# A change to a kernel

A Trainium2 kernel in raw Bass. Each change is traced through the code before it is run; then its result is given, and at the end why.

## The inputs

From the reference program:

~~~python
kernel_name = 'mk_lm_tower_d2_tok_ids256_r4_2b14bd'
~~~

The reference program's inputs, by name, type and shape:

~~~text
x: int32 [16, 1024]
itok_BS_0_255: int32 [16, 1024]
itok_BS_0_511: int32 [16, 1024]
itok_BS_0_127: int32 [16, 1024]
itok_BS_0_63: int32 [16, 1024]
itok_BS_0_3: int32 [16, 1024]
L0_tok_E_et: float32 [64, 16]
L0_tok_E_fc: float32 [64, 16]
L0_tok_E_sc: float32 [128, 16]
L0_tok_E_of: float32 [128, 16]
L0_tok_E_tt: float32 [64, 16]
L0_tok_E_rc: float32 [4, 16]
L0_tok_W: float32 [64, 96]
L0_tok_b: float32 [64]
L0_tok_gamma: float32 [64]
L0_tok_beta: float32 [64]
L0_attn_Wq: float32 [64, 64]
L0_attn_Wkv: float32 [128, 64]
L0_attn_Wproj: float32 [64, 64]
L0_attn_bproj: float32 [64]
L0_ffn_W1: float32 [64, 256]
L0_ffn_b1: float32 [256]
L0_ffn_Wg: float32 [256, 8]
L0_ffn_bg: float32 [8]
L0_ffn_Wd: float32 [8, 256, 64]
L0_ffn_bd: float32 [8, 64]
L1_attn_WQ: float32 [64, 512]
L1_attn_WK: float32 [64, 512]
L1_attn_WV: float32 [64, 512]
L1_attn_Wout: float32 [512, 64]
L1_attn_bout: float32 [64]
L1_ffn_hl_w: float32 [4, 16, 64]
L1_ffn_hl_b: float32 [4, 16]
L1_ffn_wq: float32 [4, 4, 16, 16]
L1_ffn_wk: float32 [4, 16, 16]
L1_ffn_wv: float32 [4, 16, 16]
L1_ffn_gate_w: float32 [4, 4, 64]
L1_ffn_gate_b: float32 [4, 4]
L1_ffn_ln_g: float32 [16]
L1_ffn_ln_b: float32 [16]
L1_ffn_fc1_w: float32 [16, 16]
L1_ffn_fc1_b: float32 [16]
L1_ffn_fc2_w: float32 [16, 16]
L1_ffn_fc2_b: float32 [16]
L1_ffn_fnorm_g: float32 [16]
L1_ffn_fnorm_b: float32 [16]
L1_ffn_fgate_w: float32 [4, 64]
~~~

## The kernel

This version passes the check below. Parts that the changes do not touch are left out, as marked.

~~~python
from contextlib import ExitStack
import numpy as np
import concourse.bass as bass
from concourse import mybir
F32 = mybir.dt.float32
BF16 = mybir.dt.bfloat16
FP16 = mybir.dt.float16
I32 = mybir.dt.int32
ACT = mybir.ActivationFunctionType
ALU = mybir.AluOpType
X = mybir.AxisListType.X
XY = mybir.AxisListType.XY
ds = bass.ds
P = 128
S = 1024
# ... lines 16 to 21 left out
NH, NE, D = 4, 4, 16
# ... lines 23 to 30 left out
def load_weights(k, nc, a):
# ... lines 32 to 75 left out
    k.part = sb("part", [P, 4], F32)
# ... lines 77 to 142 left out
    for n in range(NH):
        at = slice(n * D, n * D + D)
# ... lines 145 to 164 left out
def constants(k, nc):
    c = k.sem("const")
    with nc.Block() as block:
        @block.gpsimd
        def _(pool):
# ... lines 170 to 175 left out
            def cut(t, x, v, size=1):
                link(pool.affine_select(out=t, in_=t, pattern=[[0, size]], compare_op=ALU.is_gt, fill=v,
                                        base=x, channel_multiplier=-1))
            link(pool.memset(k.ident[:], 0.0))
            link(pool.affine_select(out=k.ident[:], in_=k.ident[:], pattern=[[-1, P]], compare_op=ALU.not_equal,
                                    fill=1.0, base=0, channel_multiplier=1))
# ... lines 182 to 188 left out
            link(pool.affine_select(out=k.mask_q[:], in_=k.mask_q[:], pattern=[[-1, P]], compare_op=ALU.is_ge,
                                    fill=BIG, base=0, channel_multiplier=1))
            link(pool.memset(k.mask_k[:], 0.0))
            link(pool.affine_select(out=k.mask_k[:], in_=k.mask_k[:], pattern=[[1, P]], compare_op=ALU.is_ge,
                                    fill=BIG, base=0, channel_multiplier=-1))
            b8 = k.blk8[:].rearrange("p (h d) -> p h d", h=HEADS)
            link(pool.memset(k.blk8[:], 1.0))
            link(pool.affine_select(out=b8, in_=b8, pattern=[[-8, HEADS], [0, 8]], compare_op=ALU.is_ge,
                                    fill=0.0, base=0, channel_multiplier=1))
            link(pool.affine_select(out=b8, in_=b8, pattern=[[8, HEADS], [0, 8]], compare_op=ALU.is_ge,
                                    fill=0.0, base=7, channel_multiplier=-1))
            link(pool.memset(k.sel[:], 0.0))
            for view, pattern, base in (
# ... lines 202 to 204 left out
            ):
                link(pool.affine_select(out=view, in_=view, pattern=pattern, compare_op=ALU.not_equal,
                                        fill=1.0, base=base, channel_multiplier=1))
            link(pool.iota(k.vint[:], pattern=[[0, 1]], base=0, channel_multiplier=1))
# ... lines 209 to 212 left out
            link(pool.iota(k.ranki[:], pattern=[[-1, EXPERTS]], base=EXPERTS, channel_multiplier=0))
            link(pool.tensor_copy(k.rank[:], k.ranki[:]))
            link(pool.memset(k.part[:], 0.0))
            link(pool.memset(k.part[64:128, 0:1], 1.0))
            link(pool.memset(k.part[96:128, 1:2], 1.0))
            for x, v in ((16, 1.0), (32, 0.0), (48, 1.0), (64, 0.0), (80, 1.0), (96, 0.0)):
                cut(k.part[:, 2:3], x, v)
            for x, v in ((48, 1.0), (64, 0.0)):
                cut(k.part[:, 3:4], x, v)
            link(pool.memset(k.gq[:], 0.0))
            link(pool.memset(k.gk[:], 0.0))
PREPARE = (
# ... lines 225 to 229 left out
    + [f"{w}_{x}" for w in ("wq", "wkv", "wp", "fk", "fv", "fc1", "fc2", "fg", "hl") for x in ("turn", "out")]
# ... lines 231 to 237 left out
def prepare(k, nc):
    step = k.sem("step")
    ps = k.bank
    def at(eng, name):
        i = PREPARE.index(name)
        if i:
            eng.wait_ge(step, i)
    with nc.Block() as block:
        @block.tensor
        def _(pe):
            def mm(name, out, lhsT, rhs):
                at(pe, name)
                pe.matmul(out, lhsT=lhsT, rhs=rhs, start=True, stop=True).then_inc(step, 1)
            def turn(name, out, in_):
                at(pe, name)
                n = in_.shape[0]
                pe.transpose(out, in_, k.ident[0:n, 0:n]).then_inc(step, 1)
            mm("abs_all", ps[0][0:C, 0:1], k.ones[0:C, 0:C], k.wcol[:, 0:1])
            turn("weff_turn", ps[0][0:VR, 0:C], k.wtmp[:, 3])
            for j in range(4):
                turn(f"table_turn{j}", ps[0][0:VR, 0:P], k.eblk[:, j])
            for j in range(4):
                mm(f"table{j}", ps[0][:, 0:C], k.eblkT[:, j], k.weffT[:])
            turn("wq_turn", ps[0][0:C, 0:C], k.wqn[:])
            turn("wkv_turn", ps[0][0:C, 0:2 * C], k.wkvn[:])
            turn("wp_turn", ps[0][0:C, 0:C], k.wpn[:])
            turn("fk_turn", ps[0][0:D, 0:C], k.fk[:])
            turn("fv_turn", ps[0][0:D, 0:C], k.fv[:])
            turn("fc1_turn", ps[0][0:C, 0:C], k.fc[:, 0])
            turn("fc2_turn", ps[0][0:C, 0:C], k.fc[:, 1])
            turn("fg_turn", ps[0][0:C, 0:NH], k.fgn[:])
            turn("hl_turn", ps[0][0:C + 1, 0:C], k.hln[:])
            for h in range(HEADS):
                turn(f"av_turn{h}", ps[0][0:C, 0:C], k.av[:, h * C:(h + 1) * C])
# ... lines 272 to 275 left out
            mm_.then_inc(step, 1)
            for n in range(NH):
                turn(f"fq_turn{n}", ps[0][0:D, 0:C], k.fq[:, n])
# ... lines 279 to 283 left out
        def _(pool):
            at(pool, "max_all")
            pool.partition_all_reduce(k.amaxr[:], k.amax[:], P, bass.bass_isa.ReduceOp.max).then_inc(step, 1)
        @block.sync
        def _(sp):
# ... lines 289 to 291 left out
            sp.sem_inc(step, 1)
        @block.vector
        def _(dve):
            def ts(name, out, in0, s1, s2, op0, op1=ALU.bypass):
                at(dve, name)
                dve.tensor_scalar(out, in0, s1, s2, op0, op1).then_inc(step, 1)
            def tt(name, out, in0, in1, op):
                at(dve, name)
                dve.tensor_tensor(out, in0, in1, op).then_inc(step, 1)
            def copy(name, out, in_):
                at(dve, name)
                dve.tensor_copy(out, in_).then_inc(step, 1)
            def biggest(name, out, in_):
                at(dve, name)
                dve.tensor_reduce(out, in_, X, ALU.max, apply_absolute_value=True).then_inc(step, 1)
            w, t, col = k.w[:], k.wtmp, k.wcol
            at(dve, "abs_sum")
            dve.tensor_reduce(col[:, 0:1], w, X, ALU.add, apply_absolute_value=True).then_inc(step, 1)
# ... lines 310 to 312 left out
            dve.reciprocal(col[:, 3:4], col[:, 2:3]).then_inc(step, 1)
# ... lines 314 to 352 left out
            dve.reciprocal(k.ainv[:], k.amax[:]).then_inc(step, 1)
# ... lines 354 to 370 left out
            for n in range(NH):
# ... lines 372 to 378 left out
                dve.memset(k.gk[C:C + 1, n, 2, 0:2], 1.0).then_inc(step, 1)
                copy(f"gv_out{n}", k.gsv[:, C + n * D:C + (n + 1) * D], kk)
class Chain:
    def __init__(self, eng, sem, turn, steps):
        self.eng, self.sem, self.base, self.steps, self.n = eng, sem, turn * steps, steps, 0
    def __call__(self, ins):
        self.n += 1
        ins.then_inc(self.sem, 1)
        self.eng.wait_ge(self.sem, self.base + self.n)
    def mark(self, ins):
        self.n += 1
        ins.then_inc(self.sem, 1)
    def settle(self):
        self.eng.wait_ge(self.sem, self.base + self.n)
    def fill(self, eng):
        if self.n < self.steps:
            eng.sem_inc(self.sem, self.steps - self.n)
    def end(self):
        assert self.n == self.steps, (self.n, self.steps)
def passed(eng, seen, sem, value):
    eng.wait_ge(sem, value)
    eng.sem_inc(seen, 1)
# ... lines 401 to 404 left out
def normalize(dve, link, x, out, xc, sq, st, size, var_ready, std_ready, turn):
# ... lines 406 to 410 left out
    dve.wait_ge(std_ready, turn + 1)
    link(dve.reciprocal(st[:, 3], st[:, 2]))
    link(dve.tensor_tensor(out, xc, wide(st[:, 3], size), ALU.mult))
def root(act, st, eps, size, var_ready, std_ready, turn):
    act.wait_ge(var_ready, turn + 1)
    act.activation(st[:, 2], st[:, 1], ACT.Sqrt, bias=eps, scale=1.0 / size).then_inc(std_ready, 1)
def layer0(k, nc, a):
    NB = k.NB
    ps = k.bank
    with ExitStack() as ctx:
# ... lines 421 to 485 left out
        with nc.Block() as block:
            @block.sync
            def _(sp):
                with sp.Fori(0, NB) as b:
# ... lines 490 to 493 left out
            def _(pool):
                pool.memset(vx[:, :, C:C + 1], 1.0).then_inc(s.p, 1)
                with pool.Fori(0, NB) as b:
                    passed(pool, k.seen, s.ids_in, b * 96 + 96)
                    pool.tensor_copy(idsb[:], ids[:]).then_inc(s.ids_cast, 1)
            @block.scalar
            def _(act):
                with act.Fori(0, NB) as b:
# ... lines 502 to 526 left out
            def _(pe):
# ... lines 528 to 532 left out
                with pe.Fori(0, NB) as b:
# ... lines 534 to 548 left out
                    passed(pe, k.seen, s.h_ready, b * 3 + 1)
                    turn_tokens(C, s.turn_a)
                    passed(pe, k.seen, s.xT_ready, b * 2 + 2)
# ... lines 552 to 565 left out
                    passed(pe, k.seen, s.q_done, b + 1)
# ... lines 567 to 576 left out
                    passed(pe, k.seen, s.h_ready, b * 3 + 2)
# ... lines 578 to 600 left out
            def _(dve):
                dve.sem_inc(s.done, 1)
                with dve.Fori(0, NB) as b:
                    link = Chain(dve, s.d, b, DVE_STEPS)
# ... lines 605 to 686 left out
A_TASKS = (
# ... lines 688 to 694 left out
    (("row", 0),),
# ... lines 696 to 699 left out
NEXT = ("q", "k", "v", "max", "row")
NPB = 4
def attention1(k, nc):
    heads = k.NB * HEADS
    ps = k.bank
    assert A_N % len(A_BANKS) == 0
    with ExitStack() as ctx:
# ... lines 707 to 726 left out
        s.task = k.sem("a1_task")
# ... lines 728 to 733 left out
        D_STEPS = 8
        TAKEN = {t: j for j, t in enumerate(A_LIST)}
        def listed(slot):
            j = sum(len(x) for x in A_TASKS[:slot])
# ... lines 738 to 740 left out
        def pairs(eng, head, prologue):
            prologue()
            head(0, 0, True, False)
            head(1, 1, False, False)
            with eng.Fori(1, heads // 2 - 1) as i:
                head(0, i * 2, False, False)
                head(1, i * 2 + 1, False, False)
            head(0, heads - 2, False, False)
            head(1, heads - 1, False, True)
        with nc.Block() as block:
            @block.gpsimd
            def _(pool):
                def head(par, g, first, last):
                    pool.wait_ge(s.task, A_N * g + TAKEN["den", 0] + 1)
                    for kt in range(1, T):
                        pool.wait_ge(s.exp, T * g + kt + 1)
                        if kt >= 2:
                            pool.wait_ge(s.added, (T - 1) * g + kt - 1)
                        one = prob[:, 0] if kt == 1 else total[:, par]
                        pool.tensor_tensor(total[:, par], one, prob[:, kt % NPB], ALU.add).then_inc(s.added, 1)
                pairs(pool, head, lambda: None)
            @block.scalar
            def _(act):
                def split_q(par, n, j, c):
                    act.wait_ge(s.task, A_N * n + j + 1)
                    cols = slice(c * HALF, (c + 1) * HALF)
                    act.activation(qa[:, par, cols], ps[A_BANKS[j % 3]], ACT.Copy).then_inc(s.split, 1)
                    act.activation(qb[0:C, par, cols], ps[A_BANKS[j % 3]][0:C], ACT.Copy).then_inc(s.split, 1)
                def split_k(par, n, j, c):
                    act.wait_ge(s.task, A_N * n + j + 1)
# ... lines 771 to 778 left out
                def head(par, g, first, last):
                    for kt in range(T):
                        act.wait_ge(s.scores, T * g + kt + 1)
                        if kt >= NPB:
                            act.wait_ge(s.pv, T * g + kt - NPB + 1)
                            act.wait_ge(s.added, (T - 1) * g + max(1, kt - NPB))
                        elif not first:
                            act.wait_ge(s.pv, T * g + kt - NPB + 1)
                            act.wait_ge(s.added, (T - 1) * (g - 1) + kt + T - NPB)
                        act.activation(prob[:, kt % NPB], k.psum[:, 2 * (kt % 2):2 * (kt % 2) + 2].rearrange("p b n -> p (b n)"),
                                       ACT.Exp, scale=k.escale[:]).then_inc(s.exp, 1)
                        if kt in (0, 1) and not last:
                            for j, kind, c in listed(kt):
                                if kind == "q":
                                    split_q(1 - par, g + 1, j, c)
                                if kind == "k":
                                    split_k(1 - par, g + 1, j, c)
                        if kt == 0 and not first:
                            copy_out(1 - par, g - 1)
# ... lines 798 to 800 left out
                pairs(act, head, prologue)
                copy_out(1, heads - 1)
            @block.tensor
            def _(pe):
                def task(par, n, j, kind, c, skip=False):
                    bank = ps[A_BANKS[j % 3]]
                    if skip:
                        if not (isinstance(n, int) and A_N * n + j == 0):
                            pe.wait_ge(s.task, A_N * n + j)
                        pe.sem_inc(s.task, 1)
                        return
                    if not (isinstance(n, int) and n == 0 and j < 3):
# ... lines 813 to 833 left out
                    elif kind == "row":
# ... lines 835 to 846 left out
                    last.then_inc(s.task, 1)
                def prologue():
                    for slot in range(T):
                        for j, kind, c in listed(slot):
                            task(0, 0, j, kind, c, skip=kind not in NEXT)
                def score(par, g, kt, first):
# ... lines 853 to 856 left out
                    keys = slice(kt * P, (kt + 1) * P)
                    for half in range(2):
                        bank = ps[2 * (kt % 2) + half]
                        cols = slice(half * HALF, (half + 1) * HALF)
# ... lines 861 to 863 left out
                def values(par, g, kt):
                    pe.wait_ge(s.exp, T * g + kt + 1)
                    if kt == 0 and not (isinstance(g, int) and g == 0):
# ... lines 867 to 872 left out
                def head(par, g, first, last):
                    for kt in range(T):
                        score(par, g, kt, first)
                        tasks = listed(kt)
                        for j, kind, c in tasks[:2]:
                            task(1 - par, g + 1, j, kind, c, skip=not wanted(kind, g, first, last))
                        if kt:
                            values(par, g, kt - 1)
                        elif not first:
                            values(1 - par, g - 1, T - 1)
                        for j, kind, c in tasks[2:]:
                            task(1 - par, g + 1, j, kind, c, skip=not wanted(kind, g, first, last))
                pe.wait_ge(s.start, 1)
                pairs(pe, head, prologue)
                values(1, heads - 1, T - 1)
                for j, kind in ((0, "den"), (1, "out")):
                    task(1, heads + 1, j, kind, 0)
            @block.vector
            def _(dve):
                def task(par, n, j, kind, c, link, skip=False):
                    bank = ps[A_BANKS[j % 3]]
                    if skip:
                        if not (isinstance(n, int) and A_N * n + j == 0):
# ... lines 896 to 898 left out
                    dve.wait_ge(s.task, A_N * n + j + 1)
                    cols = slice(c * HALF, (c + 1) * HALF)
# ... lines 901 to 919 left out
                    elif kind == "row":
# ... lines 921 to 934 left out
                def tasks(par, n, skipped, steps):
                    for slot in range(T):
                        for j, kind, c in listed(slot):
                            task(par, n, j, kind, c, steps, skip=kind in skipped)
                def prologue():
                    link = Chain(dve, s.d, 0, D_STEPS)
                    tasks(0, 0, ("den", "out"), link)
                    link.fill(dve)
                def head(par, g, first, last):
                    link = Chain(dve, s.d, g + 1, D_STEPS)
                    skipped = (NEXT if last else ()) + (("den", "out") if first else ())
                    tasks(1 - par, g + 1, skipped, link)
                    link.fill(dve)
                for t in (kb,):
                    dve.memset(t[C:C + 2], MSPAN).then_inc(s.start, 1)
                pairs(dve, head, prologue)
                link = Chain(dve, s.d, heads + 1, D_STEPS)
                for j, kind in ((0, "den"), (1, "out")):
                    task(1, heads + 1, j, kind, 0, link)
F_UNITS = [(half, kt, pair) for half in range(2) for kt in range(4 * half + 4) for pair in range(2)]
F_PIECES = (
    ((0, 0, 128, 0), (2, 0, 384, 128)),
    ((1, 0, 256, 0), (5, 512, 256, 256)),
    ((3, 0, 512, 0),),
    ((4, 0, 512, 0),),
    ((4, 512, 128, 0), (6, 512, 384, 128)),
    ((5, 0, 512, 0),),
    ((6, 0, 512, 0),),
    ((7, 0, 512, 0),),
    ((7, 512, 512, 0),),
)
NV = len(F_PIECES)
# ... lines 967 to 981 stand in the diff
    for at, half in ((7, 1), (15, 0)):
        slots[at].append(("gate", half))
        slots[at + 2].append(("mix", half))
        slots[at + 4].append(("sum", half))
# ... lines 986 to 992 stand in the diff
        row = []
        for kind, c in slot:
            row.append((None if kind in BANKLESS else j, kind, c))
            j += kind not in BANKLESS
        out.append(row)
    return out, j
# ... lines 999 to 1007 stand in the diff
    units = len(F_UNITS)
    groups = units // 2
    with ExitStack() as ctx:
        def sb(name, shape, dt):
            return ctx.enter_context(nc.sbuf_tensor(name, shape, dt))
        hb = sb("f_hb", [P, T, C], F32)
        hT = sb("f_hT", [C + 1, S], F32)
        sv = sb("f_sv", [P, T, 2 * C], F32)
        vh = sb("f_vh", [P, 2, T, 32], F32)
        nz = sb("f_nz", [P, NH, T, D], F32)
        qf = sb("f_qf", [P, 2, NE, S], BF16)
        kf = sb("f_kf", [P, 2, S], BF16)
        p1 = sb("f_p1", [P, 2, HALF], BF16)
        r1 = sb("f_r1", [P, 2, HALF], F32)
        p2 = sb("f_p2", [P, 2, HALF], BF16)
        prob = sb("f_prob", [P, NPF, 2, HALF], F32)
        oc = sb("f_oc", [P, 2, HALF], F32)
        rs = sb("f_rs", [P, 2, 4 * NE], F32)
        o = sb("f_o", [P, 2, 4, NE, D], F32)
        prod = sb("f_prod", [P, 2, 4, NE, NE * D], F32)
# ... lines 1028 to 1032 left out
        mx = sb("f_mx", [P, T], F32)
        mm = sb("f_mm", [P, 2, T, 2], BF16)
        s = Parts()
        s.start = k.sem("f_start")
        s.tokens = k.sem("f_tokens")
        s.task = k.sem("f_task")
        s.taken = k.sem("f_taken")
        s.part1 = k.sem("f_part1")
        s.part2 = k.sem("f_part2")
        s.laid = k.sem("f_laid")
        s.scores = k.sem("f_scores")
        s.exp = k.sem("f_exp")
        s.pv = k.sem("f_pv")
        s.copied = k.sem("f_copied")
        s.maxima = k.sem("f_maxima")
        s.o_ready = k.sem("f_o_ready")
        s.prod_ready = k.sem("f_prod_ready")
        s.lg_ready = k.sem("f_lg_ready")
        s.eg_ready = k.sem("f_eg_ready")
        s.gs_ready = k.sem("f_gs_ready")
        s.mix_ready = k.sem("f_mix_ready")
        s.d = k.sem("f_d")
# ... lines 1055 to 1074 stand in the diff
        with nc.Block() as block:
            @block.gpsimd
            def _(pool):
                def piece(par, g, n):
                    count = PIECES * (g + 1) + n + 1
                    pool.wait_ge(s.part2, count)
                    dst = kf[:, 1 - par, (n % 2) * HALF:(n % 2 + 1) * HALF] if n < 2 else \
                        qf[:, 1 - par, (n - 2) // 2, (n % 2) * HALF:(n % 2 + 1) * HALF]
                    pool.tensor_tensor(dst, r1[:, n % 2], p2[:, n % 2], ALU.subtract).then_inc(s.laid, 1)
                def mixture(m, g, kind, c):
                    mo, go = (m, g) if c == 0 else ((m + 3) % 4, g - 1)
                    if kind == "out":
                        pool.wait_ge(s.o_ready, 2 * go + c + 1)
                        pool.tensor_tensor(
                            prod[:, c], o[:, c].rearrange("p t e d -> p t (e d)").unsqueeze(2)
                            .to_broadcast([P, 4, NE, NE * D]),
                            k.gatew[:, mo].unsqueeze(1).to_broadcast([P, 4, NE, NE * D]), ALU.mult)\
                            .then_inc(s.prod_ready, 1)
                    else:
                        pool.wait_ge(s.gs_ready, 2 * go + c + 1)
                        pool.tensor_tensor(
                            prod[:, c, :, 0].rearrange("p t (e d) -> p t e d", e=NE), o[:, c],
                            gs[:, c].unsqueeze(3).to_broadcast([P, 4, NE, D]), ALU.mult)\
                            .then_inc(s.mix_ready, 1)
                def run_list(m, at, g, first, last):
                    par = m % 2
                    for slot in lists[m][0]:
                        for j, kind, c in slot:
                            if left_out(kind, c, g, first, last):
                                continue
                            if kind in ("k", "q"):
                                piece(par, g, c if kind == "k" else 2 + c)
                            if kind in ("out", "mix"):
                                mixture(m, g, kind, c)
                def head(m, b, first, last):
                    run_list(m, base(m, b), b * NH + m, first, last)
                    if m == 1:
                        tokens(b + 1)
                def tokens(b):
# ... lines 1114 to 1120 stand in the diff
                for kind in ("out", "mix"):
                    mixture(0, NB * NH, kind, 1)
            @block.scalar
            def _(act):
                def run_slot(m, u, at, g, first, last):
                    def pieces(u):
                        return [(j, c if kind == "k" else 2 + c) for j, kind, c in lists[m][0][u]
                                if kind in ("k", "q") and not left_out(kind, c, g, first, last)]
                    for j, n in pieces(u - 1) if u else ():
                        side = 2 if n < 2 else 0
                        act.wait_ge(s.taken, at + j + 1)
                        if not (isinstance(g, int) and g < 0 and n < 2):
                            act.wait_ge(s.laid, PIECES * (g + 1) + n - 1)
                        act.activation(p2[:, n % 2], r1[:, n % 2], ACT.Copy, scale=k.part[:, side + 1:side + 2])\
                           .then_inc(s.part2, 1)
                    for j, n in pieces(u):
                        side = 2 if n < 2 else 0
                        act.wait_ge(s.task, at + j + 1)
                        act.activation(p1[:, n % 2], ps[A_BANKS[(at_static[m] + j) % 3]], ACT.Copy,
                                       scale=k.part[:, side:side + 1]).then_inc(s.part1, 1)
                def copy_out(g, half):
                    act.wait_ge(s.pv, groups * g + (4 if half == 0 else groups))
                    if not (isinstance(g, int) and g == 0):
                        act.wait_ge(s.o_ready, 2 * g + half - 1)
                    act.activation(oc[:, half], ps[6], ACT.Copy).then_inc(s.copied, 1)
                def gates(g, half):
                    act.wait_ge(s.lg_ready, 2 * g + half + 1)
                    act.activation(eg[:], lg[:], ACT.Exp).then_inc(s.eg_ready, 1)
                def run_list(m, at, g, first, last):
                    for u in range(units):
                        run_slot(m, u, at, g, first, last)
# ... lines 1152 to 1157 stand in the diff
                            act.wait_ge(s.pv, groups * g + (u - NPF) // 2 + 1)
# ... lines 1159 to 1180 stand in the diff
                    n = (m + 1) % NH
                    if skip:
                        if not (isinstance(at, int) and at + j == 0):
                            pe.wait_ge(s.task, at + j)
                        pe.sem_inc(s.task, 1)
                        return
                    if kind == "turn" and not (isinstance(at, int) and at + j < 3):
                        passed(pe, k.seen, s.taken, at + j - 2)
                    elif not (isinstance(at, int) and at + j < 3):
# ... lines 1190 to 1196 stand in the diff
                        if c == 0:
                            pe.wait_ge(s.taken, at + j)
                        for x, t in enumerate(range(3 * c, min(3 * c + 3, T))):
                            last = pe.matmul(bank[:, x * P:(x + 1) * P], lhsT=hT[:, t * P:(t + 1) * P], rhs=k.gsv[:],
                                             start=(x == 0), stop=True, skip_group_check=True)
                    elif kind in ("k", "q"):
                        cols = slice((c % 2) * HALF, (c % 2 + 1) * HALF)
                        w = k.gk[:, n] if kind == "k" else k.gq[:, n, c // 2]
                        last = pe.matmul(bank, lhsT=w.rearrange("i s d -> i (s d)"), rhs=hT[:, cols], start=True, stop=True)
                    elif kind == "max":
                        e, v = c // NV, c % NV
                        if v == 0:
                            pe.wait_ge(s.laid, PIECES * (g + 1) + 2 + 2 * e + 2)
                        for x, (qt, k0, nk, col) in enumerate(F_PIECES[v]):
                            diagonal = k0 + nk == (qt + 1) * P
                            last = pe.matmul(bank[:, col:col + nk], lhsT=qf[:, par, e, qt * P:(qt + 1) * P],
                                             rhs=kf[:, par, k0:k0 + nk], start=(x == 0), stop=not diagonal,
                                             skip_group_check=True)
                            if diagonal:
                                last = pe.matmul(bank[:, col + nk - P:col + nk], lhsT=k.identb[:], rhs=k.mask_q[:],
                                                 start=False, stop=True, skip_group_check=True)
                    elif kind == "row":
                        pe.wait_ge(s.maxima, NE * (g + 1) + c + 1)
                        for t in range(T):
                            last = pe.transpose(bank[32:34].bitcast(BF16)[:, t * P:(t + 1) * P], mm[:, c % 2, t], k.identb[:])
                    elif kind == "out":
                        gh = g if c == 0 else g - 1
                        pe.wait_ge(s.copied, 2 * gh + c + 1)
                        for t in range(4):
# ... lines 1226 to 1233 stand in the diff
                    for u in range(units):
                        run_slot(m, u, at, g, first, last)
                def score(m, g, u, first):
                    half, kt, pair = F_UNITS[u]
                    par = m % 2
                    if u >= 2 or not first:
                        pe.wait_ge(s.exp, units * g + u - 1)
                    off = max(0, kt * P - half * HALF)
                    q0 = half * HALF + off
                    for x in range(2):
                        e = 2 * pair + x
                        bank = ps[2 * (u % 2) + x]
                        diagonal = kt * P >= half * HALF
                        last = pe.matmul(bank[:, 0:HALF - off], lhsT=kf[:, par, kt * P:(kt + 1) * P],
                                         rhs=qf[:, par, e, q0:(half + 1) * HALF], start=True, stop=not diagonal,
                                         skip_group_check=True)
                        if diagonal:
                            last = pe.matmul(bank[:, 0:P], lhsT=k.identb[:], rhs=k.mask_k[:], start=False, stop=True,
                                             skip_group_check=True)
                    last.then_inc(s.scores, 1)
                def values(m, g, grp):
                    half, kt, _ = F_UNITS[2 * grp]
                    par = m % 2
                    off = max(0, kt * P - half * HALF)
                    pe.wait_ge(s.exp, units * g + 2 * grp + 2)
                    if kt == 0 and not (half == 0 and isinstance(g, int) and g == 0):
                        pe.wait_ge(s.copied, 2 * g + half)
                    for e in range(NE):
                        last = pe.matmul(ps[6][32 * e:32 * e + 32, off:HALF], lhsT=vh[:, par, kt],
                                         rhs=prob[:, (2 * grp + e // 2) % NPF, e % 2, 0:HALF - off],
                                         start=(kt == 0), stop=(kt == 4 * half + 3), skip_group_check=True)
                    last.then_inc(s.pv, 1)
                def head(m, b, first, last):
                    g = b * NH + m
# ... lines 1268 to 1275 stand in the diff
                            values(m, g, (u - 3) // 2)
                        run_slot(m, u, at, g, first, last, slice(1, None))
                heads(pe, run_list, head)
                values(1, NB * NH - 1, groups - 1)
# ... lines 1280 to 1286 stand in the diff
                    if skip:
                        if j is not None:
                            if not (isinstance(at, int) and at + j == 0):
                                dve.wait_ge(s.taken, at + j)
                            dve.sem_inc(s.taken, 1)
                        return
                    if j is not None:
                        bank = ps[A_BANKS[(at_static[m] + j) % 3]]
                        dve.wait_ge(s.task, at + j + 1)
                    mo, go = (m, g) if c == 0 else ((m + 3) % 4, g - 1)
                    if kind == "turn":
                        dve.tensor_copy(hT[0:C, c * HALF:(c + 1) * HALF], bank[0:C]).then_inc(s.taken, 1)
                    elif kind == "sv":
                        t0, t1 = 3 * c, min(3 * c + 3, T)
                        dve.tensor_copy(sv[:, t0:t1], bank[:, 0:(t1 - t0) * P].rearrange("p (t x) -> p t x", x=P))\
                           .then_inc(s.taken, 1)
                    elif kind in ("k", "q"):
                        x = c if kind == "k" else 2 + c
                        if kind == "k" and c == 0:
                            if n == 0:
                                dve.wait_ge(s.taken, at + j)
                            link(dve.tensor_scalar(nz[:, n], sv[:, :, n * D:(n + 1) * D], 0.0, None, ALU.not_equal))
                        if kind == "q" and c == 0:
                            link(dve.tensor_copy(vh[:, par, :, 0:D], sv[:, :, C + n * D:C + (n + 1) * D]))
                        dve.wait_ge(s.part1, PIECES * (g + 1) + x + 1)
                        if not (isinstance(g, int) and g < 0 and x < 2):
# ... lines 1313 to 1332 left out
                    elif kind == "row":
# ... lines 1334 to 1337 left out
                        o_c = o[:, c].rearrange("p t e d -> p (t e) d")
                        link(dve.tensor_tensor(o_c, all_[:, :, 0:D], wide(rs[:, c], D), ALU.mult))
                        link(dve.tensor_tensor(
                            o[:, c], o[:, c], nz[:, mo, 4 * c:4 * c + 4].unsqueeze(2).to_broadcast([P, 4, NE, D]), ALU.mult))
                        dve.sem_inc(s.o_ready, 1)
                        dve.sem_inc(s.taken, 1)
                    elif kind == "gate":
                        dve.wait_ge(s.prod_ready, 2 * go + c + 1)
                        link(dve.tensor_reduce(lg[:], prod[:, c], X, ALU.add))
                        link(dve.tensor_tensor(lg[:], lg[:], rows(k.gateb[:, mo], 4), ALU.add))
                        link(dve.tensor_reduce(gm[:, 0], lg[:], X, ALU.max))
                        dve.tensor_tensor(lg[:], lg[:], wide(gm[:, 0], NE), ALU.subtract).then_inc(s.lg_ready, 1)
                    elif kind == "mix":
                        dve.wait_ge(s.eg_ready, 2 * go + c + 1)
                        link(dve.tensor_reduce(gm[:, 1], eg[:], X, ALU.add))
                        link(dve.reciprocal(gm[:, 2], gm[:, 1]))
                        dve.tensor_tensor(gs[:, c], eg[:], wide(gm[:, 2], NE), ALU.mult).then_inc(s.gs_ready, 1)
                    elif kind == "sum":
                        dve.wait_ge(s.mix_ready, 2 * go + c + 1)
                        bo = go // NH
                        link(dve.tensor_reduce(k.mixed[:, ds(bo * T + 4 * c, 4), mo],
                                               prod[:, c, :, 0].rearrange("p t (e d) -> p t d e", e=NE), X, ALU.add))
                def run_list(m, at, g, first, last):
                    link = Chain(dve, s.d, g + 1, D_STEPS)
                    for u in range(units):
                        for j, kind, c in lists[m][0][u]:
                            task(m, at, j, kind, c, g, left_out(kind, c, g, first, last), link)
                    assert link.n <= D_STEPS, link.n
                    link.fill(dve)
                def head(m, b, first, last):
                    run_list(m, base(m, b), b * NH + m, first, last)
                dve.memset(hT[C:C + 1], 1.0).then_inc(s.start, 1)
                dve.memset(vh[:], 0.0).then_inc(s.start, 1)
                dve.wait_ge(s.start, 2)
                dve.memset(vh[:, :, :, D:D + 1], 1.0).then_inc(s.start, 2)
                heads(dve, run_list, head)
                link = Chain(dve, s.d, NB * NH + 1, D_STEPS)
                for j, kind in ((0, "out"), (None, "gate"), (None, "mix"), (None, "sum")):
                    task(0, base(0, NB), j, kind, 1, NB * NH, False, link)
def normalize1(k, nc):
    k.mixed = k.xa[:].bitcast(F32).rearrange("p (t n d) -> p t n d", n=NH, d=D)
    with ExitStack() as ctx:
        def sb(name, shape, dt):
            return ctx.enter_context(nc.sbuf_tensor(name, shape, dt))
        xc = sb("n_xc", [P, 2, T, C], F32)
        sq = sb("n_sq", [P, 2, T, C], F32)
        st = sb("n_st", [P, 2, 4, T], F32)
        d = k.sem("n_d")
        var, std = ([k.sem(f"n_{w}{j}") for j in range(2)] for w in ("var", "std"))
        with nc.Block() as block:
            @block.scalar
            def _(act):
                with act.Fori(0, k.NB // 2) as b:
                    for j in range(2):
                        root(act, st[:, j], k.eps_ln[:], C, var[j], std[j], b)
            @block.vector
            def _(dve):
                with dve.Fori(0, k.NB // 2) as b:
                    link = Chain(dve, d, b, 12)
                    for j in range(2):
# ... lines 1398 to 1431 left out
def finish1(k, nc, out):
    NB = k.NB
    ps = k.bank
    G = T * NH
    with ExitStack() as ctx:
# ... lines 1437 to 1472 left out
        with nc.Block() as block:
            @block.scalar
            def _(act):
                with act.Fori(0, NB) as b:
                    root(act, st, k.eps_ffn[:], D, var[0], std[0], b)
                    for j in range(2):
                        cols = slice(j * HALF, (j + 1) * HALF)
# ... lines 1480 to 1487 left out
            def _(pe):
                def turn(src, sig):
# ... lines 1490 to 1493 left out
                with pe.Fori(0, NB) as b:
                    passed(pe, k.seen, s.f_ready, b + 1)
                    turn(x, s.turned)
                    passed(pe, k.seen, s.h1_ready, 2 * b + 1)
# ... lines 1498 to 1500 left out
                    passed(pe, k.seen, s.h1_ready, 2 * b + 2)
# ... lines 1502 to 1505 left out
                    passed(pe, k.seen, s.h2_ready, b + 1)
# ... lines 1507 to 1509 left out
                    passed(pe, k.seen, s.o_ready, b + 1)
                    turn(x, s.turn_o)
# ... lines 1512 to 1517 left out
            def _(dve):
                with dve.Fori(0, NB) as b:
                    link = Chain(dve, s.d, b, DVE_STEPS)
# ... lines 1521 to 1560 left out
            def _(sp):
                with sp.Fori(0, NB) as b:
# ... lines 1563 to 1565 left out
                sp.wait_ge(s.stored, 16 * NB)
_INS = ["x", "itok_BS_0_255", "itok_BS_0_511", "itok_BS_0_127", "itok_BS_0_63", "itok_BS_0_3"]
def tower(nc, NB, stop=None, **t):
    k = Parts()
    k.NB = NB
# ... lines 1571 to 1573 left out
    with ExitStack() as ctx:
# ... lines 1575 to 1578 left out
        k.h = k.sb("h", [P, NB * T, C], F32)
        k.xa = k.sb("xa", [P, NB * S], FP16)
        k.seen = k.sem("seen")
# ... lines 1582 to 1605 left out
def kernel(**inputs):
# ... lines 1607 to 1616 left out
    NB = inputs["x"].shape[0]
    args["out"] = nc.dram_tensor("out_0_dram", (NB, S, C), _mybir.dt.float32, kind="ExternalOutput").ap()
    tower(nc, NB, **args)
    r = _run(nc, [arrays], core_ids=[0])
    return r.results[0]["out_0_dram"]
~~~

## The check

Each version is built for the chip and then run in the instruction-level simulator with its race detector on. The run must end, and the outputs must be finite and agree with the reference within bounds. A version can fail by a data race, a semaphore race, a deadlock, NaN or inf, wrong values, a read of memory that it has not written, or a refusal by the build. The simulator fills memory that was never written with NaN and refuses most reads of bytes that still belong to an earlier tile. The race detector takes semaphore waits and drains, with what follows from them, as order. Queue order serves between TensorE's matmuls and transposes, except in the row-tile case below; on another engine it does not order a compute instruction's write after an earlier compute instruction's read, whatever the distance. It also counts as data races, when nothing orders them, two engines on one PSUM bank and 32-partition quadrant, reads included; two matmuls from different row tiles of one tiling mode into one bank and quadrant; and two Pool instructions in which different Q7 cores both read or both write the same 16 partitions, the cores being counted from each operand's start partition. A wait on an engine's compute instruction covers its earlier compute instructions. Most reads of SBUF or PSUM bytes last written under another tensor's name are refused, padding included.

## Change 1, to the kernel above

~~~diff
--- before.py
+++ after.py
@@ -967,15 +967,16 @@
 def f_slots(sequence):
     slots = [[] for _ in F_UNITS]
     if sequence:
-        slots[0] += [("turn", 0), ("turn", 1), ("sv", 0), ("sv", 1), ("sv", 2)]
+        for at, step in ((16, ("turn", 0)), (17, ("turn", 1)), (19, ("sv", 0)), (20, ("sv", 1)), (21, ("sv", 2))):
+            slots[at].append(step)
     slots[0] += [("k", 0)]
     slots[1] += [("k", 1)]
     slots[4] += [("out", 1)]
     slots[12] += [("out", 0)]
     for e in range(NE):
         first = (2, 5, 9, 13)[e]
-        slots[first] += [("q", 2 * e)]
-        slots[first + 1] += [("q", 2 * e + 1)]
+        slots[first].insert(0, ("q", 2 * e))
+        slots[first + 1].insert(0, ("q", 2 * e + 1))
         for v in range(NV):
             slots[5 + (e * NV + v) * 17 // (NE * NV)].append(("max", e * NV + v))
         slots[(11, 15, 19, 23)[e]].append(("row", e))
@@ -986,7 +987,7 @@
     return slots
 NPF = 6
 BANKLESS = ("gate", "mix", "sum")
-NEXT_F = ("turn", "sv", "k", "q", "max", "row")
+NEXT_F = ("k", "q", "max", "row")
 def f_numbered(sequence):
     j, out = 0, []
     for slot in f_slots(sequence):
@@ -999,9 +1000,9 @@
 def feedforward1(k, nc):
     NB = k.NB
     ps = k.bank
-    lists = [f_numbered(m == NH - 1) for m in range(NH)]
+    lists = [f_numbered(m == NH - 2) for m in range(NH)]
     sizes = [n for _, n in lists]
-    TB, L3 = sum(sizes), sizes[3]
+    TB, BEFORE = sum(sizes), sizes[2] + sizes[3]
     assert TB % len(A_BANKS) == 0
     PIECES = 2 + 2 * NE
     number = [{(kind, c): j for slot in sl for j, kind, c in slot} for sl, _ in lists]
@@ -1055,20 +1056,23 @@
         assert units % NPF == 0
         D_STEPS = 44
         def base(m, b):
-            return TB * b + L3 + sum(sizes[:m])
+            return TB * b + BEFORE + sum(sizes[:m])
         def heads(eng, run_list, head):
-            run_list(3, 0, -1, False, False)
+            run_list(2, 0, -2, False, 0)
+            run_list(3, sizes[2], -1, False, 0)
             def sequence(b, first, last):
                 for m in range(NH):
-                    head(m, b, first and m == 0, last and m == NH - 1)
+                    head(m, b, first and m == 0, max(0, m + 3 - NH) if last else 0)
             sequence(0, True, False)
             if NB > 2:
                 with eng.Fori(1, NB - 1) as b:
                     sequence(b, False, False)
             sequence(NB - 1, False, True)
         def left_out(kind, c, g, first, last):
+            if kind in ("turn", "sv"):
+                return last > 0
             if kind in NEXT_F:
-                return last
+                return last == 2 or (isinstance(g, int) and g == -2)
             if isinstance(g, int) and g < 0:
                 return True
             return first and c == 1
@@ -1114,7 +1118,7 @@
                     if isinstance(b, int) and b == NB:
                         return
                     if not (isinstance(b, int) and b == 0):
-                        passed(pool, k.seen, s.task, TB * (b - 1) + 2)
+                        passed(pool, k.seen, s.task, base(0, b - 1))
                     pool.tensor_copy(hb[:], k.mixed[:, ds(b * T, T)].rearrange("p t n d -> p t (n d)")).then_inc(s.tokens, 1)
                 tokens(0)
                 heads(pool, run_list, head)
@@ -1152,6 +1156,7 @@
                 def head(m, b, first, last):
                     g = b * NH + m
                     for u, (half, kt, pair) in enumerate(F_UNITS):
+                        run_slot(m, u, base(m, b), g, first, last)
                         off = max(0, kt * P - half * HALF)
                         act.wait_ge(s.scores, units * g + u + 1)
                         if u >= NPF or not first:
@@ -1159,22 +1164,21 @@
                         act.activation(prob[:, u % NPF, :, 0:HALF - off],
                                        k.psum[:, 2 * (u % 2):2 * (u % 2) + 2, 0:HALF - off], ACT.Exp,
                                        scale=float(np.sqrt(D))).then_inc(s.exp, 1)
-                        run_slot(m, u, base(m, b), g, first, last)
-                        if u == 2 and not first:
+                        if u == 1 and not first:
                             copy_out(g - 1, 1)
-                        if u == 10:
+                        if u == 9:
                             copy_out(g, 0)
                         if u == 8 and not first:
                             gates(g - 1, 1)
                         if u == 16:
                             gates(g, 0)
-                at_static = [(L3 + sum(sizes[:m])) % 3 for m in range(NH)]
+                at_static = [(BEFORE + sum(sizes[:m])) % 3 for m in range(NH)]
                 heads(act, run_list, head)
                 copy_out(NB * NH - 1, 1)
                 gates(NB * NH - 1, 1)
             @block.tensor
             def _(pe):
-                at_static = [(L3 + sum(sizes[:m])) % 3 for m in range(NH)]
+                at_static = [(BEFORE + sum(sizes[:m])) % 3 for m in range(NH)]
                 def task(m, at, j, kind, c, g, skip):
                     bank = ps[A_BANKS[(at_static[m] + j) % 3]]
                     par = 1 - m % 2
@@ -1190,7 +1194,7 @@
                         pe.wait_ge(s.taken, at + j - 2)
                     if kind == "turn":
                         if c == 0:
-                            passed(pe, k.seen, s.tokens, (g + 1) // NH + 1)
+                            passed(pe, k.seen, s.tokens, (g + 2) // NH + 1)
                         for t in range(4):
                             last = pe.transpose(bank[0:C, t * P:(t + 1) * P], hb[:, 4 * c + t], k.ident[:])
                     elif kind == "sv":
@@ -1226,8 +1230,8 @@
                             last = pe.transpose(bank[:, t * P:(t + 1) * P], oc[:, c, t * P:(t + 1) * P], k.ident[:])
                     last.then_inc(s.task, 1)
                 def run_slot(m, u, at, g, first, last, part=slice(None)):
-                    for j, kind, c in lists[m][0][u][part]:
-                        if j is not None:
+                    for j, kind, c in [x for x in lists[m][0][u] if x[0] is not None][part]:
+                        if True:
                             task(m, at, j, kind, c, g, left_out(kind, c, g, first, last))
                 def run_list(m, at, g, first, last):
                     pe.wait_ge(s.start, 4)
@@ -1268,8 +1272,12 @@
                     at = base(m, b)
                     pe.wait_ge(s.taken, at)
                     for u in range(units):
+                        early = lists[m][0][u][:1] and lists[m][0][u][0][1] in ("k", "q")
+                        if early:
+                            run_slot(m, u, at, g, first, last, slice(0, 1))
                         score(m, g, u, first)
-                        run_slot(m, u, at, g, first, last, slice(0, 1))
+                        if not early:
+                            run_slot(m, u, at, g, first, last, slice(0, 1))
                         if u == 1 and not first:
                             values(1 - m % 2, g - 1, groups - 1)
                         if u % 2 == 1 and u > 1:
@@ -1280,7 +1288,7 @@
                 task(0, base(0, NB), 0, "out", 1, NB * NH, False)
             @block.vector
             def _(dve):
-                at_static = [(L3 + sum(sizes[:m])) % 3 for m in range(NH)]
+                at_static = [(BEFORE + sum(sizes[:m])) % 3 for m in range(NH)]
                 def task(m, at, j, kind, c, g, skip, link):
                     par = 1 - m % 2
                     n = (m + 1) % NH
~~~

### Trace

1. The hunks, in order.
- `f_slots`: "turn" goes to slots 16 and 17, and "sv" to slots 19, 20 and 21. q pieces are inserted at the front of their slots.
- `NEXT_F`: loses "turn" and "sv".
- `lists`: the sequence list becomes m=2. `BEFORE = sizes[2] + sizes[3]`.
- `base` and `heads`: a second prologue list runs with g=-2 at 0, then list 3 at `sizes[2]` with g=-1. `last` becomes 0, 1 or 2. `left_out` changes to match.
- Pool `tokens`: waits for `base(0, b - 1)` on `s.task` before writing `hb`.
- ACT: `run_slot` comes before the exp, and `copy_out` moves to u=1 and u=9. `at_static` is rebased on three engines.
- PE: the tokens count uses (g+2). `run_slot` filters bankless entries, and k/q tasks issue before `score`.

2. `hT` overwrite. List 2 (n=3) still reads `hT` for k in slots 0 and 1, and for q in slots 2, 3, 5, 6, 9, 10, 13 and 14. Does turn overwrite it too early? The DVE copy waits `s.task` for turn 0 in slot 16, a PE task issued after q7. The Trainium skill's TensorE page states that matmuls complete in program order, so the reads are done. Closed.

3. `sv` overwrite. Its readers in list 2 are nz at slot 0 and vh at slot 2, and the new write comes at slot 19. The new `sv` is first read by list 3's k0, where n == 0 gives `dve.wait_ge(s.taken, at + j)` with j=0. That value is all of list 2, sv included.

4. `hb` and tokens. For g=4b+2 PE waits tokens (4b+4)//4+1 = b+2, which `tokens(b + 1)` supplies after head m=1. For g=-2 the value is 1, supplied by `tokens(0)`. The reads of `hb` for batch b-1 carry task numbers from TB(b-1) up to `sizes[2]` beyond it. `base(0, b - 1)` = TB(b-1)+sizes[2]+sizes[3] covers them all.

5. Final lists. `max(0, m + 3 - NH)` gives 0, 0, 1, 2. m=2 drops turn/sv but keeps k/q for head 3, and m=3 drops every NEXT_F kind. In the prologue g=-2 keeps only turn/sv, and g=-1 keeps k, q, max and row. The task numbers run 0..sizes[2], then on to BEFORE, which equals base(0,0).

6. Deadlock on the new ACT order. ACT at u waits the q task of slot u before exp u. PE issues that task before score u, and its own need is `taken` of the third task back. At u=9, `copy_out(g, 0)` waits pv for group 3, which PE issues at u=9 after score 9 from exp 7. At u=1, `copy_out(g - 1, 1)` waits the last values group of g-1, issued at PE u=1. At u=8, `gates` needs the DVE gate of slot 7, and PE can finish slot 7 on exps already issued. No cycle appears.

7. Early k/q against kf and vh. k0 of list g issues after score 23 of g-1, so pool's rewrite of that `kf` side comes after its last score. vh is copied after the q0 task at u=2, which follows values(g-1, last) at u=1. Both are ordered through `s.task`.

8. The count on `s.d`. DVE `run_list` is untouched: `link = Chain(dve, s.d, g + 1, D_STEPS)` and, at its end, `link.fill(dve)`. D_STEPS is 44. In the old prologue the only call was g=-1, base 0, and the fill brought `s.d` to 44, the base of g=0. What does the new g=-2 call do? Its base is -44. Its tasks are turn and sv, which use `then_inc(s.taken, 1)` and never call link, and skipped tasks return before any link. So n=0 and `eng.sem_inc(self.sem, self.steps - self.n)` adds 44.

9. Values afterwards. List g=-1 starts with base 0 while `s.d` is already 44. Its first link, the nz `tensor_scalar`, increments and then waits for 1, already true. Its waits run at most to 44, all already true. After its fill the total heads for 88, while g=0 has base 44 and waits from 45 on, never above 88. In a middle head g the base is 44(g+1), with 44(g+2) supplied before the list. Nothing resets `s.d`, so the surplus lasts to the tail, and each link wait lets its instruction go unfinished.

10. Does another wait restore the order? In "out", `link(dve.tensor_tensor(o_c, all_[:, :, 0:D], ...))` writes `o[:, c]` and the next `tensor_tensor` reads and rewrites it, with only the link wait between. In "gate", `lg` is reduced, then added in place, then maximised into `gm[:, 0]`, which the subtract reads. In "mix", `gm[:, 1]` feeds the reciprocal and `gm[:, 2]` the multiply. No other semaphore stands inside these groups. The Trainium skill's VectorE page warns that the drain does not make a same-engine read-after-write safe. These are unordered accesses to SBUF. `dve.sem_inc(s.o_ready, 1)` after the second `o` write is also a bare sequencer increment whose truth rested on that link wait, so pool's read of `o` loses its order too.

11. Other classes. `s.d` surplus could also confuse the fill against pending increments, a possible semaphore race. Stale statistics could give wrong values, but only if the detector let the accesses pass. Every wait is met early rather than late, so no hang follows. Lines 1313 to 1337 are left out, but the printed groups suffice.

12. Weighing. The slot moves, the tokens count and the bank numbering hold. The extra prologue list fills `s.d` by 44 without a matching shift in the Chain base, and that empties every DVE link wait in the feedforward on every schedule. The forecast is a data race between dependent DVE instructions, ahead of a possible semaphore report or wrong values.

Verdict before the run: it fails with a data race (chance of passing: 4 in 100).

### Result

The version failed with a data race.

~~~text
RaceCondition: Single-core race (core 0)
READ(f_mx) without proper synchronization with prior op WRITE(f_mx) which is DVE instruction #5551, but this READ is only synchronized with DVE instructions through #5550.
Prior Instruction I-12268 : DVE TensorReduce wait:S[f_d]>=5 out=[dt.float32@f_mx_set+4:[[8, 128], [1, 4]]] in=[dt.float32@f_mp_set:[[8, 128], [2, 4], [1, 2]]] op=AluOpType.max axis=AxisListType.X  update:S[f_d]++1
Current Instruction I-12270 : DVE TensorScalarPtr wait:S[f_d]>=6 out=[dt.bfloat16@f_mm_set:[[32, 128], [2, 8]]] in=[dt.float32@f_mx_set:[[8, 128], [1, 8]], -1] op0=AluOpType.mult reverse0=False op1=AluOpType.bypass reverse1=False apply_transpose=False is_tensor_scalar_addr=False is_scalar_tensor_tensor=False is_tensor_tensor_scan=False negate_second_output=False  update:S[f_d]++1
~~~

## Trying a fix

Steps 8 and 9 found it: I-12270 waits for `f_d` at 6 to read `f_mx` after I-12268, but the g=-2 fill already supplied 44. A repair must count that list in every Chain base, tail included, so g=-2 starts at 0 and g=-1 at 44.

~~~diff
--- before.py
+++ after.py
@@ -1367,5 +1367,5 @@
                                                prod[:, c, :, 0].rearrange("p t (e d) -> p t d e", e=NE), X, ALU.add))
                 def run_list(m, at, g, first, last):
-                    link = Chain(dve, s.d, g + 1, D_STEPS)
+                    link = Chain(dve, s.d, g + 2, D_STEPS)
                     for u in range(units):
                         for j, kind, c in lists[m][0][u]:
@@ -1380,5 +1380,5 @@
                 dve.memset(vh[:, :, :, D:D + 1], 1.0).then_inc(s.start, 2)
                 heads(dve, run_list, head)
-                link = Chain(dve, s.d, NB * NH + 1, D_STEPS)
+                link = Chain(dve, s.d, NB * NH + 2, D_STEPS)
                 for j, kind in ((0, "out"), (None, "gate"), (None, "mix"), (None, "sum")):
                     task(0, base(0, NB), j, kind, 1, NB * NH, False, link)
~~~

Bases become 0, 44, 88 and so on, each equal to the total left by the previous fill, and the tail starts at 44(NB*NH + 2), so every link wait again needs its own instruction. No count is short, hence no new hang from `f_d`. The piece and maxima counts still start at g=-1, where they should. What remains is a second fault in the moved slots, hidden by this early race; the printed orders show none. Chance of passing: 86 in 100.

The patched version passed the check.

The run confirms the rebased Chain counts with the whole of change 1 in place, in the simulator; the patched version was not run on a chip. The patch cures the fault: each link wait again needs the instruction just issued. It gives up no part of the change, and the printed lines show no other Chain on `f_d` to mend. Neither of the two hunks was tested alone. The try's "must" is too strong: leaving out `link.fill(dve)` for the g=-2 list, which makes no link call, would also leave `f_d` at 0 for the old base of g=-1; that was not run.

## Why change 1 failed

The deciding rule is the Trainium skill's VectorE page: the drain does not make a same-engine read-after-write safe, and stale reads were measured on trn2. Before the change the g=-1 list was the first to run, so `g + 1` gave it base 0 while the semaphore stood at 0. A chip would be at risk too; not run there.

The trace in hindsight. The trace's forecast was right, and steps 8 and 9 decided it. The groups named in step 10 ("out", "gate", "mix") are skipped in the prologue, so the checker met an earlier pair, whose lines are left out; the arithmetic covers it. The pass of the patched version agrees, in the simulator, with the closures of steps 2 to 7 on slots, tokens, task numbers and the new issue order. The semaphore race that step 11 held possible was not reported, and the patched version has no surplus to cause it.

To carry over. When a prologue call is added to a loop whose semaphore base is computed from an index, check that base for every call and for the tail against what earlier calls have added, including calls that only fill.
